# A change to a kernel

A Trainium2 kernel in Tile. Each change is traced through the code before it is run; then its result is given, and at the end why.

## The inputs

From the reference program:

~~~python
kernel_name = 'mk_recurrent_d2_jaxref_r8_3048f7'
~~~

The reference program's inputs, by name, type and shape:

~~~text
L0_attn_x: float32 [16, 512, 128]
L0_attn_w_in: float32 [256, 128]
L0_attn_b_in: float32 [256]
L0_attn_w_a: float32 [128, 1, 32]
L0_attn_b_a: float32 [128]
L0_attn_w_b: float32 [128, 1, 32]
L0_attn_b_b: float32 [128]
L0_attn_w_out: float32 [128, 256]
L0_attn_b_out: float32 [128]
L0_ffn_wqkv: float32 [2, 128, 1536]
L0_ffn_q_scale: float32 [2, 64]
L0_ffn_k_scale: float32 [2, 64]
L0_ffn_wo: float32 [2, 512, 128]
L0_ffn_ln_g: float32 [2, 128]
L0_ffn_ln_b: float32 [2, 128]
L0_ffn_w1: float32 [2, 128, 682]
L0_ffn_b1: float32 [2, 682]
L0_ffn_w2: float32 [2, 341, 128]
L0_ffn_b2: float32 [2, 128]
L1_attn_Wq: float32 [128, 128]
L1_attn_bq: float32 [128]
L1_attn_Wk: float32 [128, 128]
L1_attn_bk: float32 [128]
L1_attn_Wv: float32 [128, 128]
L1_attn_bv: float32 [128]
L1_attn_Wo: float32 [128, 128]
L1_attn_bo: float32 [128]
L1_ffn_gamma_x: float32 [128]
L1_ffn_gamma_slot: float32 [128]
L1_ffn_slot_embeds: float32 [8, 64, 128]
L1_ffn_w1: float32 [128, 512]
L1_ffn_w2: float32 [512, 128]
~~~

## The kernel

This version passes the check below. Parts that the changes do not touch are left out, as marked.

~~~python
from contextlib import ExitStack
import numpy as np
import concourse.bass as bass
import concourse.tile as tile
from concourse import mybir
from concourse.masks import make_identity
F32 = mybir.dt.float32
F32R = mybir.dt.float32r
BF = mybir.dt.bfloat16
AF = mybir.ActivationFunctionType
ALU = mybir.AluOpType
AX = mybir.AxisListType
PSUM = bass.MemoryType.PSUM
DRAM = bass.MemoryType.DRAM
T = 512
D = 128
NW = 6
WS = 96
HID = 341
CH = [(0, 128), (128, 128), (256, 85)]
BIG = 1.0e30
ISQ8 = 1.0 / float(np.sqrt(8.0))
SQ128 = float(np.sqrt(128.0))
NBUF = {
    "s0": 2, "q0": 4, "B0": 2, "hT0": 2, "wq0": 2, "rt0": 2, "kT0": 2, "qT0": 2, "y0": 3, "pt0": 2, "xi0": 3,
    "sa": 4, "qka": 2, "QSc": 3, "KSc": 3, "mmc": 1,
    "sd": 5, "ond": 1,
    "sb": 2, "Db": 1, "Cb": 1, "xrb": 2, "xTb": 1, "slb": 1, "prb": 1,
}
NPSUM = {"pq": 1, "sc": 1, "x": 1, "y": 1, "a": 1, "s1": 1, "s2": 1, "pv": 1}
TAGS = {"pq0": "pq", "pq1": "pq", "sc0": "sc", "sc1": "sc", "tr0": "x", "tr1": "y", "aA": "a", "aS1": "a", "aS2": "a", "aM": "a", "s1": "s1", "s2": "s2", "pv": "pv"}
TAIL = {
    ("aA", 2): ["tr0"], ("aA", 1): ["tr0"], ("aM", 2): ["tr1"], ("aM", 1): ["tr1"],
    ("s1", 1): ["s1", "pq0"], ("s2", 1): ["s2", "sc0"], ("s2", 2): ["s2", "sc0"],
}
TLS = True
CONV = 1.8
TOT = {"C": 204.0, "L0": 96.0, "A": 24.0, "S1": 57.0, "S2": 52.6, "M": 33.0}
PLAN = [("L0", 0.0, 0.98), ("L0b", 1.4, 0.98), ("A", 2.6, 0.5), ("S1", 3.282, 0.98), ("S2", 3.782, 0.98), ("M", 3.4, 0.95)]
def tables():
    f = np.float32
    half = np.arange(0, 64, 2, dtype=f)
    inv = f(1.0) / f(10000.0) ** (half / f(64))
    t = np.arange(T, dtype=f)
    fr = t[:, None] * inv[None, :]
    base = (half + f(0.4 * 64)) / f(1.4 * 64)
    power = (t - f(T // 2)) / f(32.0)
    sc = base[None, :] ** power[:, None]
    cos, sin = np.cos(fr), np.sin(fr)
    rot = np.stack(
        [
            np.concatenate([cos * sc, cos * sc], 1),
            np.concatenate([-sin * sc, sin * sc], 1),
            np.concatenate([cos / sc, cos / sc], 1),
            np.concatenate([-sin / sc, sin / sc], 1),
        ]
    ).astype(f)
    theta = f(10000.0) ** (-np.arange(0, 8, 2, dtype=f) / f(8))
    fr = t[:, None] * theta[None, :]
    rm = np.concatenate([np.cos(fr), np.sin(fr)], 1).astype(f)
    c, s = rm[:, ::2], rm[:, 1::2]
    rope = np.stack(
        [
            np.concatenate([c, s], 1),
            np.concatenate([-s, c], 1),
            np.concatenate([-c, -s], 1),
            np.concatenate([s, -c], 1),
        ]
    ).astype(f)
    tau = np.arange(64)[:, None]
    kap = np.arange(128)[None, :]
    ok = (kap >= tau) & (kap <= tau + 64)
    m = np.where(ok, 0.0, -BIG).astype(f)
    m0 = np.where(ok & (kap >= 64), 0.0, -BIG).astype(f)
    mask = np.zeros((128, 4, 128), f)
    for p in range(4):
        mask[:64, p] = m0 if p == 0 else m
        mask[64:, p] = m
    return rot, rope, mask.reshape(128, 512)
def bc_row(ap, parts):
    return ap.rearrange("(o d) -> o d", o=1).to_broadcast([parts, ap.shape[0]])
def body(ctx, tc, a):
    nc = tc.nc
    NB = a["x"].shape[0]
    V, S, G, PE = nc.vector, nc.scalar, nc.gpsimd, nc.tensor
    dma = nc.sync.dma_start
    bcp = NW * NB
    const = ctx.enter_context(tc.tile_pool(name="const", bufs=1))
    dram = ctx.enter_context(tc.tile_pool(name="dram", bufs=1, space=DRAM))
    psb = ctx.enter_context(tc.tile_pool(name="psB", bufs=1, space=PSUM))
    def pst(par, nm):
        g = TAGS[("s1", "s2", "aA", "pv")[par]]
        return psb.tile([128, 512], F32, tag=g, name=nm, bufs=NPSUM[g])
    s0d = dram.tile([NB, T, D], F32, name="s0d")
    xnd = dram.tile([NB, 128, 512], F32, name="xnd")
    xnTd = dram.tile([NB, 128, 512], F32, name="xnTd")
    part = dram.tile([WS // 4, bcp, 512], F32, name="part")
    ident = const.tile([128, 128], F32, name="ident")
    make_identity(nc, ident)
    identb = const.tile([128, 128], BF, name="identb")
    V.tensor_copy(identb, ident)
    mhalf = const.tile([128, 16], F32, name="mhalf")
    G.memset(mhalf, -0.5)
    def layer_stats(pool, src, par, nm):
        st = pool.tile([128, 4, 6], F32, tag=f"st{par}", name=f"st{nm}")
        mv = pool.tile([128, 4, 2], F32, tag=f"mv{par}", name=f"mv{nm}")
        for p in range(4):
            V.bn_stats(st[:, p, :], src[:, p, :])
            V.bn_aggr(mv[:, p, :], st[:, p, :])
        ve = pool.tile([128, 4], F32, tag=f"ve{par}", name=f"ve{nm}")
        V.tensor_scalar(ve, mv[:, :, 1], 1e-5, None, ALU.add)
        rs = pool.tile([128, 4], F32, tag=f"rs{par}", name=f"rs{nm}")
        G.tensor_tensor(rs, ve, mhalf[:, 0:4], ALU.pow)
        return mv, rs
    def normalise(dst, src, mv, rs):
        for p in range(4):
            V.tensor_scalar(dst[:, p, :], src[:, p, :], mv[:, p, 0:1], rs[:, p : p + 1], ALU.subtract, ALU.mult)
    def transpose4(dst, src, par, nm, eng):
        pt = pst(par, nm)
        for p in range(4):
            PE.transpose(pt[:, p * 128 : p * 128 + 128], src(p), ident)
        eng(dst, pt)
    wo = const.tile([128, 2, 4, 128], F32, name="wo")
    w1h = const.tile([128, 2, 2 * HID], F32R, name="w1h")
    w1l = const.tile([128, 2, 2 * HID], F32R, name="w1l")
    w2 = const.tile([128, 2, 3, 128], F32, name="w2")
    b1 = const.tile([128, 2, 2, 3], F32, name="b1")
    rot = const.tile([128, 2, 2, 4, 2, 64], F32, name="rot")
    maskb = const.tile([128, 512], BF, name="maskb")
    wqd = dram.tile([2, 4, 128, 2, 384], F32R, name="wqd")
    with ExitStack() as st:
        sp = st.enter_context(tc.tile_pool(name="setup", bufs=1))
        for l in range(2):
            wq = sp.tile([128, 1536], F32, name="wq", tag="wq")
            dma(out=wq, in_=a["wqkv"][l])
            wqh = sp.tile([128, 1536], F32R, name="wqh", tag="wqh")
            V.tensor_copy(wqh, wq)
            wql = sp.tile([128, 1536], F32R, name="wql", tag="wql")
            V.tensor_tensor(wql, wq, wqh.bitcast(F32), ALU.subtract)
            for k, t in enumerate((wqh, wql)):
                dma(out=wqd[l].rearrange("c p k n -> k p c n")[k].bitcast(F32), in_=t.bitcast(F32).rearrange("p (c n) -> p c n", c=4))
            dma(out=wo[:, l], in_=a["wo"][l].rearrange("(c p) d -> p c d", p=128))
            w1 = sp.tile([128, 2 * HID], F32, name="w1", tag="w1")
            dma(out=w1, in_=a["w1"][l])
            for j, (r, n) in enumerate(CH):
                dma(out=w2[:n, l, j, :], in_=a["w2"][l, r : r + n, :])
                for k in range(2):
                    dma(out=b1[:n, l, k, j : j + 1], in_=a["b1"][l, k * HID + r : k * HID + r + n].rearrange("(p o) -> p o", o=1))
            dma(out=w2[85:86, l, 2, :], in_=a["b2"][l : l + 1, :])
            lgb = sp.tile([128, 2], F32, name=f"lgb{l}")
            dma(out=lgb[:, 0:1], in_=a["ln_g"][l].rearrange("(p o) -> p o", o=1))
            dma(out=lgb[:, 1:2], in_=a["ln_b"][l].rearrange("(p o) -> p o", o=1))
            for k in range(2):
                for j, (r, n) in enumerate(CH):
                    pb = pst(j % 2, f"pb{l}{k}{j}")
                    PE.matmul(pb[:n, 0:1], w1[:, k * HID + r : k * HID + r + n], lgb[:, 1:2], start=True, stop=True)
                    V.tensor_tensor(b1[:n, l, k, j : j + 1], b1[:n, l, k, j : j + 1], pb[:n, 0:1], ALU.add)
            V.tensor_scalar(w1, w1, lgb[:, 0:1], None, ALU.mult)
            V.tensor_copy(w1h[:, l, :], w1)
            V.tensor_tensor(w1l[:, l, :], w1, w1h[:, l, :].bitcast(F32), ALU.subtract)
            qkb = sp.tile([128, 2, 64], F32, name=f"qkb{l}")
# ... lines 162 to 164 left out
            qks = sp.tile([128, 2, 64], F32, name=f"qks{l}")
            V.tensor_copy(qks[:, :, 0:32], qkb[:, :, 32:64])
            V.tensor_copy(qks[:, :, 32:64], qkb[:, :, 0:32])
            for i in range(4):
                rt = sp.tile([128, 4, 64], F32, name=f"rt{l}{i}", tag="rt", bufs=2)
                dma(out=rt, in_=a["rot"][i].rearrange("(n p) d -> p n d", p=128))
                sc = (qks if i % 2 else qkb)[:, i // 2, :]
                V.tensor_tensor(rot[:, l, i % 2, :, i // 2, :], rt, sc[:, None, :].to_broadcast([128, 4, 64]), ALU.mult)
        mf = sp.tile([128, 512], F32, name="mf")
        dma(out=mf, in_=a["mask"])
        V.tensor_copy(maskb, mf)
    wk0 = ctx.enter_context(tc.tile_pool(name="wk0", bufs=2))
    hbuf, vbuf = [], []
    for l in range(2):
        t = wk0.tile([128, 4, 128], F32, name=f"hbuf{l}", bufs=1)
# ... lines 180 to 182 left out
        for i in range(2):
            v = wk0.tile([128, 4, 128], F32, name=f"vbuf{l}{i}", bufs=1)
            vs = wk0.tile([128, 4, 128], F32, name=f"vsbuf{l}{i}", bufs=1)
# ... lines 186 to 189 left out
    mxd = dram.tile([2, 4, 2, 2048], F32R, name="mxd")
    scq = dram.tile([2, 512, 512], F32R, name="scq")
    sck = dram.tile([2, 512, 2, 512], F32R, name="sck")
    x1d = dram.tile([4, T, D], F32, name="x1d")
    pools = {"0": wk0}
    cnt = [0, 0]
    def mk(sid, b, dflt):
        def tl(shape, tag, dt=F32):
            cnt[0] += 1
            tg = f"{tag}{sid}"
            return pools[sid].tile(shape, dt, tag=tg, name=f"{tag}{sid}_{b}_{cnt[0]}", bufs=NBUF.get(tg, 2))
        def pt_(nm, tag=dflt):
            cnt[0] += 1
            alt = TAIL.get((tag, NB - b))
            if alt:
                tag = alt[cnt[1] % len(alt)]
                cnt[1] += 1
            return psb.tile([128, 512], F32, tag=TAGS[tag], name=f"{nm}{sid}_{b}_{cnt[0]}", bufs=NPSUM[TAGS[tag]])
        def quad(src, nm, tag=dflt):
            pt = pt_(nm, tag)
            for p in range(4):
                PE.transpose(pt[:, p * 128 : p * 128 + 128], src(p), ident)
            return pt
        def split(pt, tag):
            t = tl([128, 2, 512], tag, F32R)
            S.copy(t[:, 0, :], pt)
            V.tensor_tensor(t[:, 1, :], pt, t[:, 0, :].bitcast(F32), ALU.subtract)
            return t
        return tl, pt_, quad, split
    def mm3(out, lh, ll, rh, rl, start=True, stop=True):
        PE.matmul(out, lh, rh, start=start, stop=False)
        PE.matmul(out, lh, rl, start=False, stop=False)
        PE.matmul(out, ll, rh, start=False, stop=stop)
    def load_x(tl, b, tag):
        x = tl([128, 4, 128], tag)
        dma(out=x, in_=a["x"][b].rearrange("(n p) d -> p n d", p=128))
        return x
    def layer(b, l, box):
        tl, pt_, quad, split = mk("0", b, f"tr{l}")
        if l == 0:
            xf = tl([128, 4, 128], "xi")
            dma(out=xf, in_=xnd[b].rearrange("t (p d) -> t p d", p=4))
            box[b] = xf
        xf = box[b]
        def shift(src):
            h = hbuf[l]
            dma(out=h[:, :, 0:64], in_=src[:, :, 0:64])
            dma(out=h[1:128, :, 64:128], in_=src[0:127, :, 64:128])
            dma(out=h[0:1, 1:4, 64:128], in_=src[127:128, 0:3, 64:128])
            return h
        h = shift(xf)
        yield 4
        hT = split(quad(lambda p: h[:, p, :], "hT"), "hT")
        oT = tl([128, 4, 512], "B")
        yield 2
        def proj(c):
            wq = tl([128, 2, 384], "wq", F32R)
            G.dma_start(out=wq, in_=wqd[l, c])
            ss = tl([128, 4, 4], "ss")
            rt = tl([128, 4, 4, 64], "rt")
            v, vs = vbuf[l][c % 2]
            for p in range(4):
                pq = pt_("pq", f"pq{l}")
                cs = slice(p * 128, p * 128 + 128)
                mm3(pq[:, 0:384], hT[:, 0, cs], hT[:, 1, cs], wq[:, 0, :], wq[:, 1, :])
                q3 = pq[:, 0:256].rearrange("t (g d) -> t g d", g=4)
                sq = tl([128, 4, 64], "q")
                S.activation(sq, q3, AF.Square)
                S.copy(v[:, p, :], pq[:, 256:384])
                t1 = tl([128, 2, 2, 64], "q")
                V.tensor_tensor(
                    t1, pq[:, 0:256].rearrange("t (i h d) -> t i h d", i=2, h=2),
                    rot[:, l, 0, p, :, None, :].to_broadcast([128, 2, 2, 64]), ALU.mult,
                )
                t2 = tl([128, 2, 2, 2, 32], "q")
                V.tensor_tensor(
                    t2, pq[:, 0:256].rearrange("t (i h s d) -> t i h s d", i=2, h=2, s=2)[:, :, :, ::-1, :],
                    rot[:, l, 1, p].rearrange("t i (s d) -> t i s d", s=2)[:, :, None, :, :].to_broadcast([128, 2, 2, 2, 32]), ALU.mult,
                )
                V.tensor_reduce(ss[:, p, :], sq, AX.X, ALU.add)
                G.tensor_tensor(
                    rt[:, p].rearrange("t g d -> t (g d)"), t1.rearrange("t i h d -> t (i h d)"),
                    t2.rearrange("t i h s d -> t (i h s d)"), ALU.add,
                )
                yield 1.3
            dma(out=vs[0:64, 1:4], in_=v[64:128, 0:3])
            dma(out=vs[64:128], in_=v[0:64])
            ssf = ss.rearrange("t p g -> t (p g)")
            V.tensor_scalar(ssf, ssf, 1e-24, None, ALU.max)
            y = tl([128, 4, 4], "y")
            G.tensor_tensor(y.rearrange("t p g -> t (p g)"), ssf, mhalf, ALU.pow)
            G.tensor_tensor(rt[:, :, 2:4], rt[:, :, 2:4], y[:, :, 2:4, None].to_broadcast([128, 4, 2, 64]), ALU.mult)
            yield 0.5
            pj[c] = (rt, y, v, vs)
        def turn(c):
            rt, y, v, vs = pj.pop(c)
            qT = tl([128, 512], "qT")
            S.copy(qT, quad(lambda p: rt[:, p, 0:2, :].rearrange("t g d -> t (g d)"), "qT"))
            yield 1
            kT = tl([128, 512], "kT")
            S.copy(kT, quad(lambda p: rt[:, p, 2:4, :].rearrange("t g d -> t (g d)"), "kT"))
            yield 1
            pj[c] = (qT, kT, y, v, vs)
        def attend(c):
            qT, kT, y, v, vs = pj.pop(c)
            prTs = []
            for hh in range(2):
                r0 = 64 * hh
                sc = pt_("sc", f"sc{l}")
                s4 = sc.rearrange("t (p k) -> t p k", p=4)
                for u in range(8):
                    q0 = 64 * (u % 2)
                    k0 = 64 * max(u - 1, 0)
                    PE.matmul(
                        s4[q0 : q0 + 64, u // 2, :],
                        qT[r0 : r0 + 64, 64 * u : 64 * u + 64],
                        kT[r0 : r0 + 64, k0 : k0 + 128] if u else kT[r0 : r0 + 64, None, 0:64].to_broadcast([64, 2, 64]),
                        start=(u < 2), stop=False,
                    )
                PE.matmul(sc, identb, maskb, start=False, stop=True)
                yield 1.2
                m = tl([128, 4], "m")
                V.tensor_reduce(m, s4, AX.X, ALU.max, negate=True)
                V.tensor_tensor(m, m, y[:, :, hh], ALU.mult)
                pr = tl([128, 4, 128], "s")
                sm = tl([128, 4], "sm")
                for p in range(4):
                    S.activation(pr[:, p, :], s4[:, p, :], AF.Exp, bias=m[:, p : p + 1], scale=y[:, p, hh : hh + 1], accum_out=sm[:, p : p + 1])
                V.reciprocal(sm, sm)
                G.tensor_tensor(pr, pr, sm[:, :, None].to_broadcast([128, 4, 128]), ALU.mult)
                yield 1.5
                prT = tl([128, 512], "pt")
                S.copy(prT, quad(lambda p: pr[:, p, :], "prT"))
                prTs.append(prT)
                yield 1
            po = pt_("po")
            for u in range(8):
                for hh in range(2):
                    PE.matmul(
                        po[64 * hh : 64 * hh + 64, 64 * u : 64 * u + 64],
                        (v if u % 2 else vs)[:, u // 2, 64 * hh : 64 * hh + 64],
                        prTs[hh][:, 64 * u : 64 * u + 64],
                        start=True, stop=True,
                    )
            S.copy(oT[:, c, :], po)
            yield 2
        pj = {}
        yield from proj(0)
        for c in range(4):
# ... lines 339 to 341 left out
            yield from attend(c)
        pw = pt_("pw")
        for p in range(4):
            for c in range(4):
                PE.matmul(pw[:, p * 128 : p * 128 + 128], oT[:, c, p * 128 : p * 128 + 128], wo[:, l, c, :], start=(c == 0), stop=(c == 3))
        V.tensor_tensor(xf, xf, pw.rearrange("t (p d) -> t p d", p=4), ALU.add)
        yield 4
        h = shift(xf)
        yield 3
        mv, rs = layer_stats(wk0, h, "_0", f"C{b}{l}")
        hn = tl([128, 4, 128], "s")
        normalise(hn, h, mv, rs)
        yield 3
        hnT = split(quad(lambda p: hn[:, p, :], "hnT"), "hT")
        hh = tl([128, 3, 512], "B")
        G.memset(hh[64:128, 2, :], 1.0)
        yield 2
        for j, (r, n) in enumerate(CH):
            pg = pt_("pg")
            cs = slice(HID + r, HID + r + n)
            mm3(pg[:n], w1h[:, l, cs], w1l[:, l, cs], hnT[:, 0, :], hnT[:, 1, :])
            S.activation(hh[:n, j, :], pg[:n], AF.Identity, bias=b1[:n, l, 1, j : j + 1])
            yield 0.8
        S.activation(hh[:, 0:2, :], hh[:, 0:2, :], AF.Gelu)
        S.activation(hh[:85, 2, :], hh[:85, 2, :], AF.Gelu)
        for j, (r, n) in enumerate(CH):
            pa = pt_("pa")
            cs = slice(r, r + n)
            mm3(pa[:n], w1h[:, l, cs], w1l[:, l, cs], hnT[:, 0, :], hnT[:, 1, :])
            V.scalar_tensor_tensor(hh[:n, j, :], pa[:n], b1[:n, l, 0, j : j + 1], hh[:n, j, :], ALU.add, ALU.mult)
            yield 0.8
        pw = pt_("pw2")
        for p in range(4):
            for j, (r, n) in enumerate(CH):
                n1 = 86 if j == 2 else n
                PE.matmul(pw[:, p * 128 : p * 128 + 128], hh[:n1, j, p * 128 : p * 128 + 128], w2[:n1, l, j, :], start=(j == 0), stop=(j == 2))
        V.tensor_tensor(xf, xf, pw.rearrange("t (p d) -> t p d", p=4), ALU.add)
        yield 3
    def pre(b):
        g0 = box.pop(b)
        tl, pt_, quad, split = mk("a", b, "aA")
        x = load_x(tl, b, "s")
        s0 = tl([128, 4, 128], "s")
        dma(out=s0, in_=s0d[b].rearrange("(n p) d -> p n d", p=128))
        th = tl([128, 4, 128], "s")
        S.activation(th, g0, AF.Tanh, scale=0.5)
        V.scalar_tensor_tensor(th, th, 1.0, g0, ALU.add, ALU.mult)
        G.tensor_tensor(th, th, s0, ALU.mult)
        x1 = tl([128, 4, 128], "s")
        V.scalar_tensor_tensor(x1, th, 0.5, x, ALU.mult, ALU.add)
        dma(out=x1d[b % 4].rearrange("(n p) d -> p n d", p=128), in_=x1)
        yield 3
        mv, rs = layer_stats(pools["a"], x1, "_a", f"D{b}")
        xn1 = tl([128, 4, 128], "s")
        normalise(xn1, x1, mv, rs)
        nn = tl([128, 4], "nn")
        V.tensor_tensor(nn, mv[:, :, 1], rs, ALU.mult)
        V.tensor_tensor(nn, nn, rs, ALU.mult)
        V.tensor_scalar(nn, nn, 128.0, 1e-24, ALU.mult, ALU.max)
        rr = tl([128, 4], "rr")
        G.tensor_tensor(rr, nn, mhalf[:, 0:4], ALU.pow)
# ... lines 403 to 409 left out
        xnT = tl([128, 512], "s")
        S.copy(xnT, quad(lambda p: xn1[:, p, :], "xnT"))
        yield 1
        qk = [tl([128, 4, 128], "qk") for _ in range(2)]
        Vt = Vts[b % 2]
        for p in range(4):
            py = pt_("py")
            PE.matmul(py[:, :384], xnT[:, p * 128 : p * 128 + 128], wl1, start=True, stop=True)
            yb = tl([128, 48, 4, 2], "s")
            V.tensor_tensor(yb.rearrange("t h i e -> t (h i e)"), py[:, :384], bl1, ALU.add)
            t1 = tl([128, 48, 2, 4], "s")
            t2 = tl([128, 48, 2, 4], "s")
            for k_, t in ((0, t1), (1, t2)):
                G.tensor_tensor(
                    t, yb[:, :, None, :, k_].to_broadcast([128, 48, 2, 4]),
                    rope[:, k_, p].rearrange("t (a i) -> t a i", a=2)[:, None, :, :].to_broadcast([128, 48, 2, 4]), ALU.mult,
                )
            t1f = t1.rearrange("t h a i -> t (h a i)")
            t2f = t2.rearrange("t h a i -> t (h a i)")
            for i in range(2):
                G.tensor_tensor(qk[i][:, p, :], t1f[:, 128 * i : 128 * i + 128], t2f[:, 128 * i : 128 * i + 128], ALU.add)
            G.tensor_tensor(
                Vt[:, p, 0:144].rearrange("t (h r) -> t h r", r=9)[:, :, 0:8], t1f[:, 256:384].rearrange("t (h i) -> t h i", i=8),
                t2f[:, 256:384].rearrange("t (h i) -> t h i", i=8), ALU.add,
            )
            yield 2
# ... lines 436 to 450 left out
    def first(b):
        tl, pt_, quad, split = mk("c", b, "aS1")
        for G_ in range(4):
            QS = tl([128, 512], "QS", F32R)
            KS = tl([128, 2, 512], "KS", F32R)
# ... lines 456 to 459 left out
            for qt in range(4):
                for g in range(4):
                    sc = pt_("s1", "s1")
                    r0 = 64 * (g // 2)
                    PE.matmul(sc, QS[r0 : r0 + 64, qt * 128 : qt * 128 + 128], KS[r0 : r0 + 64, g % 2, :], start=True, stop=True)
                    V.tensor_reduce(mx[:, g, qt : qt + 1], sc, AX.X, ALU.max)
                    yield 0.7
            pm = pt_("pm")
            PE.transpose(pm[:16, 0:128], mx.rearrange("t g q -> t (g q)"), ident)
            mm = tl([16, 2, 128], "mm", F32R)
            S.activation(mm[:, 0, :], pm[:16, 0:128], AF.Copy, scale=-1.0)
            V.scalar_tensor_tensor(mm[:, 1, :], pm[:16, 0:128], -1.0, mm[:, 0, :].bitcast(F32), ALU.mult, ALU.subtract)
            dst = mxd[b % 2, G_]
# ... lines 473 to 477 left out
    def second(b):
        tl, pt_, quad, split = mk("d", b, "aS2")
        on = tl([128, 4, 2, 4, 2, 8], "on")
        Vt = Vts[b % 2]
        for G_ in range(4):
            QS, KS = qks.pop((b, G_))
            pv = pt_("pv", "pv")
            for kt in range(4):
                es = []
                for g in range(4):
                    sc = pt_("s2", "s2")
                    r0 = 64 * (g // 2)
                    PE.matmul(sc, KS[r0 : r0 + 64, g % 2, kt * 128 : kt * 128 + 128], QS[r0 : r0 + 64, :], start=True, stop=True)
                    e = tl([128, 512], "s")
                    S.activation(e, sc, AF.Exp, scale=ISQ8)
                    es.append(e)
                    yield 0.6
                for g in range(4):
                    hd = 8 * (g % 2) + 2 * G_ + g // 2
                    q = 2 * (g % 2) + g // 2
                    PE.matmul(
                        pv[32 * q : 32 * q + 32, :], Vt[:, kt, 9 * hd : 9 * hd + 32], es[g],
                        start=(kt == 0), stop=(kt == 3),
                    )
            ou = tl([128, 512], "s")
            S.copy(ou, pv)
            yield 0.5
            pu4 = quad(lambda p: ou[:, p * 128 : p * 128 + 128], "pu").rearrange("t (p g r) -> t p g r", p=4, g=4)
            ri = tl([128, 4, 4], "ri1")
            V.reciprocal(ri, pu4[:, :, :, 8])
            V.tensor_tensor(
                on[:, :, :, G_].rearrange("t p s h r -> t p s (h r)"), pu4[:, :, :, 0:8],
                ri[:, :, :, None].to_broadcast([128, 4, 4, 8]), ALU.mult,
            )
            yield 0.8
        x1 = tl([128, 4, 128], "s")
        dma(out=x1, in_=x1d[b % 4].rearrange("(n p) d -> p n d", p=128))
        o5 = on.rearrange("t p s a h (i e) -> t p (s a h) i e", e=2)
        t1 = tl([128, 4, 16, 2, 4], "s")
        t2 = tl([128, 4, 16, 2, 4], "s")
        for k_, t in ((0, t1), (1, t2)):
            for hf in range(2):
                G.tensor_tensor(
                    t[:, :, :, hf, :], o5[:, :, :, :, k_],
                    rope[:, 2 + k_, :, None, 4 * hf : 4 * hf + 4].to_broadcast([128, 4, 16, 4]), ALU.mult,
                )
        ao = tl([128, 4, 128], "s")
        G.tensor_tensor(ao.rearrange("t p c -> t (p c)"), t1.rearrange("t p h a i -> t (p h a i)"), t2.rearrange("t p h a i -> t (p h a i)"), ALU.add)
        yield 3
        aoT = tl([128, 512], "s")
        S.copy(aoT, quad(lambda p: ao[:, p, :], "aoT"))
        pw = pt_("pwo")
        for p in range(4):
            PE.matmul(pw[:, p * 128 : p * 128 + 128], aoT[:, p * 128 : p * 128 + 128], wol1, start=True, stop=True)
        s1 = tl([128, 4, 128], "s")
        V.tensor_tensor(s1, pw.rearrange("t (p d) -> t p d", p=4), bol1[:, None, :].to_broadcast([128, 4, 128]), ALU.add)
        yield 2
        Cx, prx = prs.pop(b)
        for s2 in range(2):
            pu = pt_("puo")
            for i in range(2):
                p = 2 * s2 + i
                for st_ in range(4):
                    PE.matmul(pu[:, i * 129 : i * 129 + 129], Cx[:, st_, p * 128 : p * 128 + 128], prx[:, st_, :], start=(st_ == 0), stop=(st_ == 3))
            u3 = pu[:, 0:258].rearrange("s (i d) -> s i d", i=2)
            rc = tl([128, 2], "rc")
            V.reciprocal(rc, u3[:, :, 128])
            V.tensor_scalar(rc, rc, 0.5, None, ALU.mult)
            th = tl([128, 2, 128], "s")
            for i in range(2):
                S.activation(th[:, i, :], u3[:, i, 0:128], AF.Tanh, scale=rc[:, i : i + 1])
            V.scalar_tensor_tensor(th, th, 1.0, u3[:, :, 0:128], ALU.add, ALU.mult)
            G.tensor_tensor(th, th, s1[:, 2 * s2 : 2 * s2 + 2, :], ALU.mult)
            for i in range(2):
                V.scalar_tensor_tensor(x1[:, 2 * s2 + i, :], th[:, i, :], rc[:, i : i + 1], x1[:, 2 * s2 + i, :], ALU.mult, ALU.add)
            yield 2
        dma(out=a["out"][b].rearrange("(n p) d -> p n d", p=128), in_=x1)
        yield 0
    def moe(b, xrs, prs):
        xr = xrs.pop(b)
        tl, pt_, quad, split = mk("b", b, "aM")
        xrT = split(quad(lambda p: xr[:, p, 0:128], "xrT"), "xT")
        yield 1
        Dx = tl([128, 4, 512], "D")
        for k_ in range(4):
            pl = pt_("plT")
            cs = slice(k_ * 128, k_ * 128 + 128)
            mm3(pl, seh[:, cs], sel[:, cs], xrT[:, 0, :], xrT[:, 1, :])
            m = tl([128, 1], "m")
            V.tensor_reduce(m, pl, AX.X, ALU.max, negate=True)
            e = tl([128, 512], "s")
            S.activation(e, pl, AF.Exp, bias=m)
            pe = pt_("plTT")
            for p in range(4):
                PE.transpose(pe[:, p * 128 : p * 128 + 128], e[:, p * 128 : p * 128 + 128], ident)
            S.copy(Dx[:, :, cs], pe.rearrange("t (p s) -> t p s", p=4))
            yield 2
        sl = tl([128, 4, 128], "sl")
        for s2 in range(2):
            psl = pt_("psl")
            for i in range(2):
                st_ = 2 * s2 + i
                for p in range(4):
                    PE.matmul(psl[:, i * 129 : i * 129 + 129], Dx[:, p, st_ * 128 : st_ * 128 + 128], xr[:, p, :], start=(p == 0), stop=(p == 3))
            rc = tl([128, 2], "rc")
            V.reciprocal(rc, psl[:, 0:258].rearrange("s (i d) -> s i d", i=2)[:, :, 128])
            for i in range(2):
                S.activation(sl[:, 2 * s2 + i, :], psl[:, i * 129 : i * 129 + 128], AF.Copy, scale=rc[:, i : i + 1])
            yield 2
        slT = tl([128, 512], "s")
        S.copy(slT, quad(lambda p: sl[:, p, :], "slT"))
        yield 1
        hf_ = tl([128, 4, 512], "D")
        for j in range(4):
            ph = pt_("ph")
            PE.matmul(ph, wf1[:, j * 128 : j * 128 + 128], slT, start=True, stop=True)
            S.copy(hf_[:, j, :], ph)
            yield 1
        S.activation(hf_, hf_, AF.Gelu)
        yield 1
        prx = tl([128, 4, 129], "pr")
        G.memset(prx[:, :, 128:129], 1.0)
        pp = pt_("pp")
        for st_ in range(4):
            for j in range(4):
                PE.matmul(pp[:, st_ * 128 : st_ * 128 + 128], hf_[:, j, st_ * 128 : st_ * 128 + 128], wf2[:, j, :], start=(j == 0), stop=(j == 3))
        S.copy(prx[:, :, 0:128], pp.rearrange("s (a d) -> s a d", a=4))
        Cx = tl([128, 4, 512], "C")
        for p in range(4):
            pl = pt_("pl")
            cs = slice(p * 128, p * 128 + 128)
            mm3(pl, xrT[:, 0, cs], xrT[:, 1, cs], seh, sel)
            m = tl([128, 1], "m")
            V.tensor_reduce(m, pl, AX.X, ALU.max, negate=True)
            e = tl([128, 512], "s")
            S.activation(e, pl, AF.Exp, bias=m)
            pe = pt_("plT")
            for k_ in range(4):
                PE.transpose(pe[:, k_ * 128 : k_ * 128 + 128], e[:, k_ * 128 : k_ * 128 + 128], ident)
            S.copy(Cx[:, :, cs], pe.rearrange("s (k t) -> s k t", k=4))
            yield 2
        prs[b] = (Cx, prx)
        yield 4
    def conv():
        with ExitStack() as st:
            big = st.enter_context(tc.tile_pool(name="big", bufs=1))
            wk = st.enter_context(tc.tile_pool(name="wk", bufs=2))
            winT = big.tile([128, 256], F32, name="winT")
            dma(out=winT, in_=a["w_inT"])
            binb = big.tile([128, 2, 128], F32, name="binb")
            for k in range(2):
                dma(out=binb[:, :, 64 * k : 64 * k + 64], in_=bc_row(a["b_in"], 128).rearrange("p (k c j) -> p k c j", k=2, c=2)[:, k])
            bab = big.tile([bcp, 2, 128], F32, name="bab")
            dma(out=bab[:, 0, :], in_=bc_row(a["b_a"], bcp))
            dma(out=bab[:, 1, :], in_=bc_row(a["b_b"], bcp))
            woutT = big.tile([128, 2, 128], F32, name="woutT")
# ... lines 634 to 636 left out
            boutb = big.tile([bcp, 128], F32, name="boutb")
            dma(out=boutb, in_=bc_row(a["b_out"], bcp))
            Z = big.tile([128, 128, WS], F32, name="Z")
            xnTs = []
            for i in range(2):
                t = big.tile([128, 32 + T + 64], F32, name=f"xnTp{i}")
                V.memset(t, 0.0)
                xnTs.append(t)
            for ck in range(2):
                wc = winT.rearrange("p (k c j) -> p c k j", k=2, c=2)[:, ck]
                for b in range(NB):
                    xnT = xnTs[b % 2]
                    if ck == 0:
                        xt = wk.tile([128, 4, 128], F32, tag="xA", name=f"xA{b}")
# ... lines 651 to 653 left out
                        dma(out=xnd[b], in_=xt.rearrange("t p d -> t (p d)"))
                        pt = pst(2 + b % 2, f"ptA{b}")
                        for p in range(4):
                            PE.transpose(pt[:, p * 128 : p * 128 + 128], xt[:, p, :], ident)
                        S.copy(xnT[:, 32 : 32 + T], pt)
                        dma(out=xnTd[b], in_=xnT[:, 32 : 32 + T])
                    else:
                        dma(out=xnT[:, 32 : 32 + T], in_=xnTd[b])
                    for w2 in range(2):
                        pz = pst(w2, f"pz{ck}_{b}_{w2}")
                        for i in range(3):
                            w = 3 * w2 + i
                            PE.matmul(pz[:, i * 128 : i * 128 + 128], xnT[:, WS * w : WS * w + 128], wc, start=True, stop=True)
                        V.tensor_tensor(
                            Z[:, :, :bcp].rearrange("r c (w b) -> r w c b", b=NB)[:, 3 * w2 : 3 * w2 + 3, :, b],
                            pz[:, 0:384].rearrange("r (w c) -> r w c", w=3),
                            binb[:, ck][:, None, :].to_broadcast([128, 3, 128]),
                            ALU.add,
                        )
                    yield 1.7 if ck else 2.5
                G.memset(Z[0:32, :, 0:NB], 0.0)
                for g in range(13):
                    c0 = 5 * g
                    n = min(5, 64 - c0)
                    tp = wk.tile([128, 2, 5, WS], F32, tag="toep", name=f"toep{ck}_{g}")
                    res = []
                    for k, nm in enumerate(("wpad_a", "wpad_b")):
# ... lines 681 to 684 left out
                        for j in range(n):
                            PE.matmul(pc[:bcp, j * WS : (j + 1) * WS], Z[:, 64 * k + c0 + j, :bcp], tp[:, k, j, :], start=True, stop=True)
                        cv = wk.tile([bcp, 5, WS], F32, tag=f"cv{k}", name=f"cv{ck}_{g}_{k}", bufs=1)
                        V.tensor_tensor(
# ... lines 689 to 693 left out
                        th = wk.tile([bcp, 5, WS], F32, tag=f"th{k}", name=f"th{ck}_{g}_{k}", bufs=1)
# ... lines 695 to 702 left out
                for q in range(WS // 4):
# ... lines 704 to 707 left out
                    yt = wk.tile([128, 4, bcp], F32, tag="yt", name=f"yt{ck}_{q}")
                    S.copy(yt, ptv)
                    so = wk.tile([bcp, 512], F32, tag="so", name=f"so{ck}_{q}")
# ... lines 711 to 730 left out
    def late():
        nonlocal rope, wl1, bl1, wol1, bol1, wf1, wf2, seh, sel
        const2 = ctx.enter_context(tc.tile_pool(name="const2", bufs=1))
        pers = ctx.enter_context(tc.tile_pool(name="pers", bufs=1))
        for i in range(2):
            Vt = pers.tile([128, 4, 168], F32, name=f"Vt{i}")
            G.memset(Vt, 1.0)
            Vts.append(Vt)
        wk1 = ctx.enter_context(tc.tile_pool(name="wk1", bufs=2))
        for k in "abcd":
            pools[k] = wk1
        def tmp(shape, nm):
            return wk1.tile(shape, F32, tag="sa", name=nm, bufs=NBUF["sa"])
# ... lines 744 to 756 left out
        rope = const2.tile([128, 4, 4, 8], F32, name="rope")
        wl1 = const2.tile([128, 384], F32, name="wl1")
        bl1 = const2.tile([128, 384], F32, name="bl1")
        wol1 = const2.tile([128, 128], F32, name="wol1")
        bol1 = const2.tile([128, 128], F32, name="bol1")
        wf1 = const2.tile([128, 512], F32, name="wf1")
        wf2 = const2.tile([128, 4, 128], F32, name="wf2")
        seh = const2.tile([128, 512], F32R, name="seh")
        sel = const2.tile([128, 512], F32R, name="sel")
# ... lines 766 to 770 left out
        dma(out=wol1, in_=a["WoT"])
        dma(out=bol1, in_=bc_row(a["bo"], 128))
        dma(out=wf1, in_=a["wf1"])
        dma(out=wf2, in_=a["wf2"].rearrange("(j p) d -> p j d", p=128))
        gx = const2.tile([128, 2], F32, name="gx")
        dma(out=gx[:, 0:1], in_=a["gamma_x"].rearrange("(p o) -> p o", o=1))
        dma(out=gx[:, 1:2], in_=a["gamma_slot"].rearrange("(p o) -> p o", o=1))
        V.tensor_scalar(wf1, wf1, gx[:, 0:1], None, ALU.mult)
        gg = const2.tile([128, 1], F32, name="gg")
        V.tensor_tensor(gg, gx[:, 0:1], gx[:, 1:2], ALU.mult)
        se = tmp([128, 4, 128], "se")
        dma(out=se, in_=a["slots"].rearrange("(n p) d -> p n d", p=128))
        sq = tmp([128, 4, 128], "sesq")
        ss = const2.tile([128, 4], F32, name="sess")
# ... lines 785 to 787 left out
        sr = const2.tile([128, 4], F32, name="sesr")
# ... lines 789 to 798 left out
    box, xrs, prs = {}, {}, {}
# ... lines 800 to 818 left out
    rot, rope, mask = tables()
    def wpad(n):
        w = np.asarray(inputs[n])
        return np.pad(w.reshape(w.shape[0], w.shape[2]), ((0, 0), (96, 96)))
# ... lines 823 to 859 left out
def program(arrays):
    import concourse.bacc as bacc
    nc = bacc.Bacc("TRN2", target_bir_lowering=False, num_devices=1)
    a = {}
    named = {}
    for k, v in arrays.items():
        named[f"in_{k}_dram"] = v
        a[k] = nc.dram_tensor(f"in_{k}_dram", v.shape, mybir.dt.from_np(v.dtype), kind="ExternalInput").ap()
    a["out"] = nc.dram_tensor("out_0_dram", arrays["x"].shape, F32, kind="ExternalOutput").ap()
    with tile.TileContext(nc, schedule_with_timeline_sim=TLS) as tc, ExitStack() as ctx:
        body(ctx, tc, a)
    return nc, named
def kernel(**inputs):
    from concourse.bass_utils import run_bass_kernel_spmd
    nc, named = program(arrays_of(inputs))
    r = run_bass_kernel_spmd(nc, [named], core_ids=[0])
    return r.results[0]["out_0_dram"]
~~~

## The check

Each version is built for the chip and then run in the instruction-level simulator with its race detector on. The run must end, and the outputs must be finite and agree with the reference within bounds. A version can fail by a data race, a semaphore race, a deadlock, NaN or inf, wrong values, a read of memory that it has not written, or a refusal by the build. The simulator fills memory that was never written with NaN and refuses most reads of bytes that still belong to an earlier tile. Tile gives a tile its slot at its first write; tiles of one tag take their slots in the order in which the code first writes them, while other ready work may be reordered; a deadlock over slots is found when the kernel is built.

## Change 1, to the kernel above

~~~diff
--- before.py
+++ after.py
@@ -25,7 +25,7 @@
     "s0": 2, "q0": 4, "B0": 2, "hT0": 2, "wq0": 2, "rt0": 2, "kT0": 2, "qT0": 2, "y0": 3, "pt0": 2, "xi0": 3,
     "sa": 4, "qka": 2, "QSc": 3, "KSc": 3, "mmc": 1,
     "sd": 5, "ond": 1,
-    "sb": 2, "Db": 1, "Cb": 1, "xrb": 2, "xTb": 1, "slb": 1, "prb": 1,
+    "sb": 3, "Db": 1, "gmb": 2, "xrb": 2, "xTb": 1, "slb": 1, "prb": 1,
 }
 NPSUM = {"pq": 1, "sc": 1, "x": 1, "y": 1, "a": 1, "s1": 1, "s2": 1, "pv": 1}
 TAGS = {"pq0": "pq", "pq1": "pq", "sc0": "sc", "sc1": "sc", "tr0": "x", "tr1": "y", "aA": "a", "aS1": "a", "aS2": "a", "aM": "a", "s1": "s1", "s2": "s2", "pv": "pv"}
@@ -35,7 +35,7 @@
 }
 TLS = True
 CONV = 1.8
-TOT = {"C": 204.0, "L0": 96.0, "A": 24.0, "S1": 57.0, "S2": 52.6, "M": 33.0}
+TOT = {"C": 204.0, "L0": 93.0, "A": 24.0, "S1": 57.0, "S2": 52.6, "M": 33.0}
 PLAN = [("L0", 0.0, 0.98), ("L0b", 1.4, 0.98), ("A", 2.6, 0.5), ("S1", 3.282, 0.98), ("S2", 3.782, 0.98), ("M", 3.4, 0.95)]
 def tables():
     f = np.float32
@@ -146,7 +146,10 @@
                 dma(out=w2[:n, l, j, :], in_=a["w2"][l, r : r + n, :])
                 for k in range(2):
                     dma(out=b1[:n, l, k, j : j + 1], in_=a["b1"][l, k * HID + r : k * HID + r + n].rearrange("(p o) -> p o", o=1))
-            dma(out=w2[85:86, l, 2, :], in_=a["b2"][l : l + 1, :])
+            b2 = sp.tile([1, 128], F32, name=f"b2{l}")
+            dma(out=b2, in_=a["b2"][l : l + 1, :])
+            V.tensor_scalar(b2, b2, 0.0625, None, ALU.mult)
+            dma(out=w2[85:86, l, 2, :], in_=b2)
             lgb = sp.tile([128, 2], F32, name=f"lgb{l}")
             dma(out=lgb[:, 0:1], in_=a["ln_g"][l].rearrange("(p o) -> p o", o=1))
             dma(out=lgb[:, 1:2], in_=a["ln_b"][l].rearrange("(p o) -> p o", o=1))
@@ -237,9 +240,14 @@
             dma(out=h[1:128, :, 64:128], in_=src[0:127, :, 64:128])
             dma(out=h[0:1, 1:4, 64:128], in_=src[127:128, 0:3, 64:128])
             return h
-        h = shift(xf)
-        yield 4
-        hT = split(quad(lambda p: h[:, p, :], "hT"), "hT")
+        yield 1
+        pt = pt_("hT")
+        PE.matmul(pt[64:128, 0:1], ident[0:64, 64:128], ident[0:64, 0:1], start=True, stop=True)
+        for p in range(4):
+            n = 128 if p < 3 else 127
+            PE.transpose(pt[0:64, p * 128 : p * 128 + 128], xf[:, p, 0:64], ident)
+            PE.transpose(pt[64:128, p * 128 + 1 : p * 128 + 1 + n], xf[:n, p, 64:128], ident[:n, :n])
+        hT = split(pt, "hT")
         oT = tl([128, 4, 512], "B")
         yield 2
         def proj(c):
@@ -354,7 +362,7 @@
         yield 3
         hnT = split(quad(lambda p: hn[:, p, :], "hnT"), "hT")
         hh = tl([128, 3, 512], "B")
-        G.memset(hh[64:128, 2, :], 1.0)
+        G.memset(hh[64:128, 2, :], 16.0)
         yield 2
         for j, (r, n) in enumerate(CH):
             pg = pt_("pg")
@@ -362,8 +370,7 @@
             mm3(pg[:n], w1h[:, l, cs], w1l[:, l, cs], hnT[:, 0, :], hnT[:, 1, :])
             S.activation(hh[:n, j, :], pg[:n], AF.Identity, bias=b1[:n, l, 1, j : j + 1])
             yield 0.8
-        S.activation(hh[:, 0:2, :], hh[:, 0:2, :], AF.Gelu)
-        S.activation(hh[:85, 2, :], hh[:85, 2, :], AF.Gelu)
+        S.activation(hh, hh, AF.Gelu)
         for j, (r, n) in enumerate(CH):
             pa = pt_("pa")
             cs = slice(r, r + n)
@@ -532,25 +539,11 @@
         s1 = tl([128, 4, 128], "s")
         V.tensor_tensor(s1, pw.rearrange("t (p d) -> t p d", p=4), bol1[:, None, :].to_broadcast([128, 4, 128]), ALU.add)
         yield 2
-        Cx, prx = prs.pop(b)
-        for s2 in range(2):
-            pu = pt_("puo")
-            for i in range(2):
-                p = 2 * s2 + i
-                for st_ in range(4):
-                    PE.matmul(pu[:, i * 129 : i * 129 + 129], Cx[:, st_, p * 128 : p * 128 + 128], prx[:, st_, :], start=(st_ == 0), stop=(st_ == 3))
-            u3 = pu[:, 0:258].rearrange("s (i d) -> s i d", i=2)
-            rc = tl([128, 2], "rc")
-            V.reciprocal(rc, u3[:, :, 128])
-            V.tensor_scalar(rc, rc, 0.5, None, ALU.mult)
-            th = tl([128, 2, 128], "s")
-            for i in range(2):
-                S.activation(th[:, i, :], u3[:, i, 0:128], AF.Tanh, scale=rc[:, i : i + 1])
-            V.scalar_tensor_tensor(th, th, 1.0, u3[:, :, 0:128], ALU.add, ALU.mult)
-            G.tensor_tensor(th, th, s1[:, 2 * s2 : 2 * s2 + 2, :], ALU.mult)
-            for i in range(2):
-                V.scalar_tensor_tensor(x1[:, 2 * s2 + i, :], th[:, i, :], rc[:, i : i + 1], x1[:, 2 * s2 + i, :], ALU.mult, ALU.add)
-            yield 2
+        gm, rc = prs.pop(b)
+        G.tensor_tensor(s1, s1, gm, ALU.mult)
+        for p in range(4):
+            V.scalar_tensor_tensor(x1[:, p, :], s1[:, p, :], rc[:, p : p + 1], x1[:, p, :], ALU.mult, ALU.add)
+        yield 2
         dma(out=a["out"][b].rearrange("(n p) d -> p n d", p=128), in_=x1)
         yield 0
     def moe(b, xrs, prs):
@@ -602,22 +595,35 @@
             for j in range(4):
                 PE.matmul(pp[:, st_ * 128 : st_ * 128 + 128], hf_[:, j, st_ * 128 : st_ * 128 + 128], wf2[:, j, :], start=(j == 0), stop=(j == 3))
         S.copy(prx[:, :, 0:128], pp.rearrange("s (a d) -> s a d", a=4))
-        Cx = tl([128, 4, 512], "C")
-        for p in range(4):
-            pl = pt_("pl")
-            cs = slice(p * 128, p * 128 + 128)
-            mm3(pl, xrT[:, 0, cs], xrT[:, 1, cs], seh, sel)
-            m = tl([128, 1], "m")
-            V.tensor_reduce(m, pl, AX.X, ALU.max, negate=True)
-            e = tl([128, 512], "s")
-            S.activation(e, pl, AF.Exp, bias=m)
-            pe = pt_("plT")
-            for k_ in range(4):
-                PE.transpose(pe[:, k_ * 128 : k_ * 128 + 128], e[:, k_ * 128 : k_ * 128 + 128], ident)
-            S.copy(Cx[:, :, cs], pe.rearrange("s (k t) -> s k t", k=4))
+        gm = tl([128, 4, 128], "gm")
+        rc = tl([128, 4], "rg")
+        for s2 in range(2):
+            pu = pt_("puo")
+            u3 = pu[:, 0:258].rearrange("s (i d) -> s i d", i=2)
+            for i in range(2):
+                p = 2 * s2 + i
+                pl = pt_("pl")
+                cs = slice(p * 128, p * 128 + 128)
+                mm3(pl, xrT[:, 0, cs], xrT[:, 1, cs], seh, sel)
+                m = tl([128, 1], "m")
+                V.tensor_reduce(m, pl, AX.X, ALU.max, negate=True)
+                e = tl([128, 512], "s")
+                S.activation(e, pl, AF.Exp, bias=m)
+                ct = tl([128, 512], "s")
+                S.copy(ct, quad(lambda k_: e[:, k_ * 128 : k_ * 128 + 128], "plT"))
+                yield 2
+                for st_ in range(4):
+                    PE.matmul(u3[:, i, :], ct[:, st_ * 128 : st_ * 128 + 128], prx[:, st_, :], start=(st_ == 0), stop=(st_ == 3))
+            V.reciprocal(rc[:, 2 * s2 : 2 * s2 + 2], u3[:, :, 128])
+            V.tensor_scalar(rc[:, 2 * s2 : 2 * s2 + 2], rc[:, 2 * s2 : 2 * s2 + 2], 0.5, None, ALU.mult)
+            th = gm[:, 2 * s2 : 2 * s2 + 2, :]
+            for i in range(2):
+                p = 2 * s2 + i
+                S.activation(th[:, i, :], u3[:, i, 0:128], AF.Tanh, scale=rc[:, p : p + 1])
+            V.scalar_tensor_tensor(th, th, 1.0, u3[:, :, 0:128], ALU.add, ALU.mult)
             yield 2
-        prs[b] = (Cx, prx)
-        yield 4
+        prs[b] = (gm, rc)
+        yield 2
     def conv():
         with ExitStack() as st:
             big = st.enter_context(tc.tile_pool(name="big", bufs=1))
~~~

### Trace

1. The diff, in order.
 - NBUF: `sb` goes from 2 to 3, `Cb` is removed, `gmb` is added with 2.
 - TOT: `L0` goes from 96.0 to 93.0, a pacing number.
 - Setup: `b2` passes through a [1,128] tile, is scaled by 0.0625 and sent by DMA to `w2[85:86, l, 2, :]`.
 - Layer, first half: `shift(xf)` is replaced by one [64,1] matmul and eight transposes into one PSUM tile.
 - Layer, second half: the memset of `hh[64:128, 2, :]` becomes 16.0, and the two Gelu calls become one over all of `hh`.
 - `second`: the combine matmuls and gate go; it now pops `(gm, rc)`.
 - `moe`: combine and gate move in. `pu`, `pl` and `plT` all use the default PSUM tag, and `e` and `ct` use `sb`.

2. SBUF space. `sb` tiles are [128,512] F32, 2 KiB per partition, so a third buffer adds 2 KiB. `gmb` is 2 x 2 KiB. `Cb` was [128,4,512], 8 KiB. The `wk1` sum is +2 +4 -8 = -2 KiB, plus tiny `rgb` tiles. The two `b2` tiles add 1 KiB at most in the setup pool, which closes before `wk0` opens. Space closes.

3. Bias row. Does 16.0 survive Gelu, and does the product give b2? Chunk 2 has n=85. The Identity activation writes `hh[:85, 2, :]`, so partitions 85 to 127 keep 16.0. Gelu at 16 is 16 up to the table's small error. The `pa` step writes only `[:85]`. The last matmul reads `hh[:86, 2, ...]`, so row 85 contributes 16 x (b2 x 0.0625) = b2. The wider Gelu reads chunks 0 and 1 in full (n=128 each), chunk 2 partitions 0 to 84 from Identity and 85 to 127 from the memset. Every byte has a writer.

4. The `b2` tile: the DMA writes it, VectorE scales it in place on partition 0, and a DMA moves it to partition 85. Tile orders all three through the named tile. `w2` is F32, so no cast occurs on this sync-queue DMA. Closed.

5. The shifted transpose. The old `h` had `h[0:1, 0, 64:128]` outside the shift's DMAs; the new code writes zero there through the matmul. `ident[0:64, 64:128]` is an off-diagonal block, all zero, with K=64 and M=64; the moving operand is `ident[0:64, 0:1]`. Output: `pt[64:128, 0:1]` = 0.
 - p=0: the upper transpose covers columns 1 to 128 from 128 rows.
 - p=1: columns 129 to 256.
 - p=2: columns 257 to 384.
 - p=3: n=127, columns 385 to 511, from `xf[:127]`.
 Columns 0 and 1..511 tile the upper half exactly; the lower half is 4 x 128. Column p*128+1+t takes `xf[t,p]`, which is the same one-step delay as the three DMAs. Column 512 is never touched.

6. Do the new PE writes disturb one another? `start=True` clears bits in the bank for quadrants 2 and 3, not data, as the Trainium skill's PSUM page states. No later instruction into this tile accumulates, because each transpose overwrites, so the zero column remains. The outputs start at partitions 0 and 64. All writers are TensorE, and the skill's TensorE page has matmuls completing in program order. Its PSUM page warns about different row tiles writing one bank: the K=64 matmul uses row groups 0 and 1 while the transposes with 128 or 127 rows use all four, so they overlap in row groups and are not separate concurrent row tiles. The split reads all 512 columns of all 128 partitions, all written. Closed.

7. The box tile: for l=0 `xf` comes from DMA, and for l=1 from the earlier layer's add. Both write it under that name before the transposes. The later `shift(xf)` after attention still uses `hbuf`; its untouched cell still depends on left-out lines.

8. `second`: `s1` [128,4,128] times `gm` [128,4,128] on GpSimd, both SBUF. Then `rc[:, p : p + 1]` for p 0 to 3 scales and adds to `x1`. Previously x1 += (tanh(0.5u)+1)·u_raw·s1·0.5/sum; the new `gm` holds (tanh+1)·u_raw and `rc` holds 0.5/sum. The algebra is the same. The order of generators that fill `prs` is partly left out, but the name and key are unchanged.

9. `moe`, PSUM. `mk("b", b, "aM")` makes the default tag `aM`, and `TAGS["aM"]` is `"a"`. `NPSUM["a"]` is 1: one slot. Question: are two of these tiles ever needed at once? With s2=0:
 - `pu = pt_("puo")` is only the call; no slot is taken until its first write.
 - i=0: `mm3(pl, ...)` writes `pl`, taking the slot. `V.tensor_reduce(m, pl, ...)` and `S.activation(e, pl, ...)` read it; it is released.
 - `quad(..., "plT")` takes the slot, `S.copy(ct, ...)` reads it; it is released.
 - `PE.matmul(u3[:, i, :], ct[...], prx[...])` is the first write of `pu`; it takes the slot.
 - i=1: `mm3(pl, ...)` on a new `pl` needs a slot of tag `a`. `pu` holds the only one.

10. When is `pu` released? Its last accesses are `V.reciprocal(rc[...], u3[:, :, 128])`, the Tanh activations and `V.scalar_tensor_tensor(th, th, 1.0, u3[:, :, 0:128], ...)`. The reciprocal reads column 128 of both i=0 and i=1, so it follows the i=1 matmuls into `u3[:, 1, :]`. Those read `ct` of i=1, copied from `plT` of i=1, made from `e`, made from `pl` of i=1. So `pl`(i=1) waits for the release of `pu`, and that release waits for `pl`(i=1). The cycle is closed.

11. Could some path supply another bank? Reordering of ready work cannot help: within one tag first writes go in code order, and `pu`'s first write stands before the second `pl`. `TAIL` changes the tag for the last two batches: `("aM", 2)` and `("aM", 1)` give `["tr1"]`, which is `"y"`, with `NPSUM["y"]` = 1. That list has one entry, so all of `moe`'s tiles again share one slot. For earlier batches the tag stays `a`. The eight PSUM tags of one bank each already fill the 8 banks. No batch escapes.

12. Was the old code free of this? In it the `puo` tiles in `second` were filled from the SBUF tile `Cx` with no other PSUM tile in between, and `moe` held `pl` and `pe` one after the other. The interleaving is new.

13. Remaining places. The `sb` slots: `e` and `ct` per trip, with 3 slots, are read and released in order; `prx` is read by all trips within `moe` and then freed. PSUM reads are by VectorE and ScalarE only. The last `V.scalar_tensor_tensor` mixes `th` in SBUF with one PSUM input, legal. These close.

14. Weighing. Values, space and the transposed shift hold up on the printed lines. The slot cycle in `moe` is independent of schedule and arises at the first `moe` batch, at s2=0, i=1, and is found while the kernel is built. The forecast is a deadlock over the single PSUM slot of tag `a`.

Verdict before the run: it deadlocks (chance of passing: 3 in 100).

### Result

The version deadlocked.

~~~text
DeadlockException: Deadlock detected!
Tile prb_1_1948_10380 (needed by I-10381, InstMemset from kernel.py::592) is waiting for a slot of tag 'prb' of pool 'wk1' (bufs=1); all of that tag's slots are held by prb_0_1293_7972.
Tile xrb_3_2425_12124 (needed by I-12125, InstMemset from kernel.py::412) is waiting for a slot of tag 'xrb' of pool 'wk1' (bufs=2); all of that tag's slots are held by xrb_1_1115_7314, xrb_2_1770_9716.
Tile plb_0_1331_8113 (needed by I-8114, InstMatmult from kernel.py::223) is waiting for a slot of tag 'a' of pool 'psB' (bufs=1); all of that tag's slots are held by puob_0_1297_7994.
Tile xi0_6_2638_12916 (needed by I-12917, InstDMACopy from kernel.py::234) is waiting for a slot of tag 'xi0' of pool 'wk0' (bufs=3); all of that tag's slots are held by xi0_3_821_6119, xi0_4_1328_8100, xi0_5_1983_10508.
Tile QSc_1_1831_9969 (needed by I-9971, InstDMACopy from kernel.py::464) is waiting for a slot of tag 'QSc' of pool 'wk1' (bufs=3); all of that tag's slots are held by QSc_0_1342_8164, QSc_1_1504_8763, QSc_1_1678_9332.
Tile KSc_1_1832_9970 (needed by I-9972, InstDMACopy from kernel.py::464) is waiting for a slot of tag 'KSc' of pool 'wk1' (bufs=3); all of that tag's slots are held by KSc_0_1343_8165, KSc_1_1505_8764, KSc_1_1679_9333.
Tile s1c_1_1714_9461 (needed by I-9462, InstMatmult from kernel.py::471) is waiting for a slot of tag 's1' of pool 'psB' (bufs=1); all of that tag's slots are held by s1c_1_1708_9429.
Tile mxc_1_1680_9336 (needed by I-9431, InstTensorReduce from kernel.py::472) is waiting for a slot of tag 'mxc' of pool 'wk1' (bufs=2); all of that tag's slots are held by mxc_0_1344_8168, mxc_1_1506_8767.
Tile wq0_6_2822_13600 (needed by I-13601, InstDMACopy from kernel.py::255) is waiting for a slot of tag 'wq0' of pool 'wk0' (bufs=2); all of that tag's slots are held by wq0_6_2659_12997, wq0_6_2717_13195.
If the tiles on a line above must be live at the same time, raise bufs= for their tag or give some of them another tag.
[cut]
~~~

## Trying a fix

Steps 9 and 10 found it: `plb_0_1331_8113` waits for tag `a` (`bufs=1`), held by `puob_0_1297_7994`. The message is cut. Both `ct` tiles must exist before `pu` is first written; all eight banks are taken, so reordering is the cure tried here.

~~~diff
--- before.py
+++ after.py
@@ -599,4 +599,5 @@
         rc = tl([128, 4], "rg")
         for s2 in range(2):
+            cts = []
             pu = pt_("puo")
             u3 = pu[:, 0:258].rearrange("s (i d) -> s i d", i=2)
@@ -613,6 +614,8 @@
                 S.copy(ct, quad(lambda k_: e[:, k_ * 128 : k_ * 128 + 128], "plT"))
                 yield 2
+                cts.append(ct)
+            for i in range(2):
                 for st_ in range(4):
-                    PE.matmul(u3[:, i, :], ct[:, st_ * 128 : st_ * 128 + 128], prx[:, st_, :], start=(st_ == 0), stop=(st_ == 3))
+                    PE.matmul(u3[:, i, :], cts[i][:, st_ * 128 : st_ * 128 + 128], prx[:, st_, :], start=(st_ == 0), stop=(st_ == 3))
             V.reciprocal(rc[:, 2 * s2 : 2 * s2 + 2], u3[:, :, 128])
             V.tensor_scalar(rc[:, 2 * s2 : 2 * s2 + 2], rc[:, 2 * s2 : 2 * s2 + 2], 0.5, None, ALU.mult)
~~~

In tag `a` the order becomes `pl`, `plT`, `pl`, `plT`, `pu`, each released before the next, with no yield while `pu` is held. The new risk is tag `sb`: the first `ct` is live together with the second `e`, then with the second `ct`, within its 3 slots. Space and yields are unchanged. What remains is a second fault that the build deadlock hid, such as in the shifted transpose or the bias row at 16.0. Chance of passing: 86 in 100.

The patched version was refused by the build.

~~~text
DOES NOT COMPILE: (Matmult: I-354)Source Kernel "program:"File "kernel.py",line 249 [INTERNAL_ERROR] [NCC_IBIR151] PSUM partition on transpose matrix multiplication outputs must be 0, got partition 64 instead!
[cut]
~~~

### A second try, on top of the first

The run no longer reports the slot deadlock; the first fault is gone, and another that it hid now shows. The message, which is cut, refuses `I-354`: a transpose must write PSUM from partition 0 and got partition 64. The change brought that in with `PE.transpose(pt[64:128, p * 128 + 1 : p * 128 + 1 + n], ...)`; every other printed transpose writes from partition 0, the lower half here included. Steps 5 and 6 checked columns and bits, not this rule. The repair tried here puts the same columns at partitions 64 to 127 without transpose mode. A plain matmul gives `lhsT.T @ rhs`; with `xf[:n, p, 64:128]` as `lhsT` and `ident[:n, :n]` as `rhs` that is the same [64, n] block. `attend` already writes F32 matmuls to `po[64 * hh : 64 * hh + 64, ...]`.

~~~diff
--- before.py
+++ after.py
@@ -247,5 +247,5 @@
             n = 128 if p < 3 else 127
             PE.transpose(pt[0:64, p * 128 : p * 128 + 128], xf[:, p, 0:64], ident)
-            PE.transpose(pt[64:128, p * 128 + 1 : p * 128 + 1 + n], xf[:n, p, 64:128], ident[:n, :n])
+            PE.matmul(pt[64:128, p * 128 + 1 : p * 128 + 1 + n], xf[:n, p, 64:128], ident[:n, :n], start=True, stop=True)
         hT = split(pt, "hT")
         oT = tl([128, 4, 512], "B")
~~~

No printed transpose then writes at partition 64. Each upper matmul is a complete group, so clearing the bits of quadrants 2 and 3 leaves column 0 and earlier columns intact. Tile counts, space and order are unchanged. The remaining risks are that an F32 product with the identity rounds differently from a transpose, that Gelu at 16.0 errs, and that the simulator, not yet reached, shows a further fault. The F32 matmul form is already used elsewhere, which weighs towards passing. Chance of passing: 87 in 100.

The patched version passed the check.

The run confirms both repairs together, though not on a chip; the build after the first try had already shown that the first repair alone removes the slot deadlock. The patch cures both faults: the combine matmuls of a pair now follow both copies to `ct`, and the upper half goes without transpose mode. The first try's "Both `ct` tiles must exist before `pu` is first written" holds for one `pu` of tag `a` that takes both columns; a separate `pu` for each column, drained before the next `pl`, would also do. No other printed place needs mending.

## Why change 1 failed

The rule comes from the check's text: Tile gives a slot at the first write, in code order within a tag, so with one slot no tile may wait, before its release, for a later tile of its tag. Before the change, `puo` was filled in `second` from the SBUF tile `Cx`, with no other PSUM tile between.

The second rule comes from the build: as its message puts it for this F32 transpose, the output in PSUM must start at partition 0. Before the change, `shift` moved the halves by DMA, and `quad` transposed all 128 columns to partitions from 0.

On a chip. The build stops while the instructions are being ordered, so no program exists and nothing reaches a chip.

The trace in hindsight. The forecast was right, and steps 9 and 10 decided it. Steps 5 and 6 counted the columns and the bits of the shifted transposes but did not ask at which partition a transpose may write; the deadlock hid that refusal until the first try. So step 6's "Closed" came too early, and step 14's statement that the transposed shift holds up on the printed lines is false. Recounted: 2 + 4 - 8 = -2 KiB for `sb`, `gmb` and `Cb`; columns 385 to 511 for n=127; eight PSUM tags of one bank each; one entry in each `aM` list of `TAIL`. Step 7 leaves the cell of `hbuf` to left-out lines, and step 8 the filling order of `prs`. The patched version ran the bias scaling, the shifted columns and the gate algebra within the check's bounds, with the upper half as plain matmuls.

To carry over. When a tile stays in use while other tiles of its tag are written, as one filled over several loop trips may, count the slots and check whether its releasing read depends on a tile of that tag first written after it. With `bufs=1`, any tile whose releasing read depends on a tile of its tag first written after it closes a cycle. For an F32 transpose, check also that its PSUM output starts at partition 0: a build that stops at a deadlock has not yet tested that.
